# A change to a kernel

A Trainium2 kernel in raw Bass. Each change is traced through the code before it is run; then its result is given, and at the end why.

## The inputs

The reference program's inputs, by name, type and shape:

~~~text
x: float32 [2, 1024, 256]
cond_256: float32 [2, 64]
L0_cond_q_right: float32 [4, 64]
L0_cond_spectral_gate: float32 [1, 1, 1, 64]
L1_cond_Wq: float32 [256, 256]
L1_cond_Wk: float32 [256, 256]
L1_cond_Wv: float32 [256, 256]
L1_cond_Wo: float32 [256, 256]
L1_cond_g1w: float32 [256, 64]
L1_cond_g1b: float32 [256]
L1_cond_b1w: float32 [256, 64]
L1_cond_b1b: float32 [256]
L1_cond_g2w: float32 [256, 64]
L1_cond_g2b: float32 [256]
L1_cond_b2w: float32 [256, 64]
L1_cond_b2b: float32 [256]
L1_cond_gate_w: float32 [1024, 256]
L1_cond_hid_w: float32 [1024, 256]
L1_cond_out_w: float32 [256, 1024]
~~~

## The kernel

This version passes the check below. Parts that the changes do not touch are left out, as marked.

~~~python
import concourse.bass as bass
from concourse import mybir
from contextlib import ExitStack
P = 128
BATCH, SEQ, D = 2, 1024, 256
HEADS, DH = 16, 16
HIDDEN = 1024
QUAT = D // 4
DT = 64
TOK = BATCH * SEQ
NT = TOK // P
CT = 4
CW = CT * P
NCH = NT // CT
BCH = NCH // BATCH
KT = D // P
GH = 4
NG = BATCH * HEADS // GH
LT = SEQ // P
HALF = 512
NHALF = SEQ // HALF
HT_Q = HALF // P
VW = DH + 1
Q_PARTS = ((0, 3), (1, 2), (2, 1))
K_PARTS = (0, 1, 2, 0, 1, 0)
PROD_ROWS = DH * len(K_PARTS)
ALL_ROWS = PROD_ROWS + 3
SLOTS = 3
EB = 3
PR = 8
LEAD = 10
HT = HIDDEN // P
QEPS, NEPS = 1e-8, 1e-6
def build(nc, x, cond, q_right, gate, wq, wk, wv, wo, g1w, g1b, b1w, b1b, g2w, g2b, b2w, b2b,
          gate_w, hid_w, out_w, out):
    f32, f32r, bf16 = mybir.dt.float32, mybir.dt.float32r, mybir.dt.bfloat16
    ALU, ACT, AX = mybir.AluOpType, mybir.ActivationFunctionType, mybir.AxisListType
    ctx = ExitStack()
    with ctx:
        def sb(name, shape, dt, scope=None):
            return (scope or ctx).enter_context(nc.sbuf_tensor(name, shape, dt))
        def sem(name):
            return ctx.enter_context(nc.semaphore(name))
# ... lines 44 to 61 left out
        v_sb = sb("v_sb", [P, NT, HEADS, VW], f32, scope_b)
        q_st = [sb(f"q_st{i}", [P, GH, SEQ], bf16, scope_b) for i in range(SLOTS)]
        k_st = [sb(f"k_st{i}", [P, GH, SEQ], bf16, scope_b) for i in range(SLOTS)]
        scope_p = ExitStack()
        par_rows = sb("par_rows", [15, P], f32, scope_p)
# ... lines 67 to 77 left out
        xs = [sb(f"xs{i}", [P, CT, D], f32, scope_p) for i in range(2)]
        xf = sb("xf", [P, KT, CW], f32, scope_p)
        xn_hi = [sb(f"xn_hi{i}", [P, KT, CW], f32r, scope_p) for i in range(2)]
        xn_lo = [sb(f"xn_lo{i}", [P, KT, CW], f32r, scope_p) for i in range(2)]
        qk_rest = [sb(f"qk_rest{i}", [P, CW], f32, scope_p) for i in range(3)]
        qk_parts = [sb(f"qk_parts{i}", [P, 3, CW], bf16, scope_p) for i in range(4)]
# ... lines 84 to 94 left out
        yn_f = sb("yn_f", [P, KT, CW], f32, scope_b)
        yn_hi = [sb(f"yn_hi{i}", [P, KT, CW], f32r, scope_b) for i in range(BCH)]
        yn_lo = [sb(f"yn_lo{i}", [P, KT, CW], f32r, scope_b) for i in range(BCH)]
        scope_b.close()
        yn_hi += [sb(f"yn_hi{i}", [P, KT, CW], f32r) for i in range(BCH, NCH)]
        yn_lo += [sb(f"yn_lo{i}", [P, KT, CW], f32r) for i in range(BCH, NCH)]
        silu_g = [sb(f"silu_g{i}", [P, CW], f32) for i in range(2)]
        h_f = [sb(f"h_f{i}", [P, CW], f32) for i in range(2)]
        h_hi = [sb(f"h_hi{i}", [P, CW], f32r) for i in range(3)]
        h_lo = [sb(f"h_lo{i}", [P, CW], f32r) for i in range(3)]
        psum = ctx.enter_context(nc.psum_tensor("psum", [P, 8, 512], f32))
        scr_qk = nc.dram_tensor("scr_qk", (2, 3, D, TOK), bf16, kind="Internal").ap()
        scr_max = nc.dram_tensor("scr_max", (NG * NHALF, 3, GH * HALF), bf16, kind="Internal").ap()
        plan, bank_total = {}, [0] * 8
        before = {}
        def plan_tile(key, bank):
            before[key] = bank_total[bank]
            bank_total[bank] += 1
            plan[key] = (len(plan), bank, bank_total[bank])
        def qkv(c):
            return [("QK", c, j) for j in range(4)] + [("V", c, pair) for pair in range(2)]
        NSTEP = NG * NHALF * LT
        UNITS = NG * GH * LT
        GU = GH * LT
        HU = GH * HT_Q
        T_AT = 4
        first_items = ([("max", u) for u in range(HU + T_AT)] + [("T", 0)]
                       + [("max", u) for u in range(HU + T_AT, HU + LEAD)])
        def unit(u):
            half, h, t = u % GU // HU, u % HU // HT_Q, u % HT_Q
            return u // GU, h, half * HT_Q + t
        half_done = NSTEP // BATCH
        placed = {half_done + d: item for d, item in (
            (3, ("a_T", 0, 0)), (5, ("a_T", 0, 1)), (7, ("WO", 0, 0)), (9, ("WO", 0, 1)),
            (11, ("a_T", 1, 0)), (13, ("a_T", 1, 1)), (15, ("WO", 1, 0)), (18, ("WO", 1, 1)),
            (20, ("y_T", 0, 0)), (22, ("y_T", 0, 1)), (30, ("y_T", 1, 0)), (32, ("y_T", 1, 1)))}
        fw_first = half_done + 40
        for r in range(6):
            placed[fw_first + 4 * r] = ("FW", 2 * r)
            placed[fw_first + 4 * r + 1] = ("FW", 2 * r + 1)
        fw_loads = {fw_first - 6: 0} | {fw_first + 4 * r - 2: r for r in range(1, 6)}
        square_steps = {half_done + 9: (0, 0), half_done + 11: (0, 1), half_done + 17: (1, 0), half_done + 20: (1, 1)}
        mean_steps = {half_done + 13: 0, half_done + 22: 1}
        scale_steps = {half_done + 15: 0, half_done + 25: 1}
        def max_items(step):
            items = []
            if step % LT == 1 and step > LT:
                items.append(("O", step // LT - 1))
            if step in placed:
                items.append(placed[step])
            first = HU + LEAD + 2 * step
            if first % HU == T_AT and first // HU - 1 < NG * NHALF:
                items.append(("T", first // HU - 1))
            items += [("max", u) for u in (first, first + 1) if u < UNITS]
            return items
        max_no = {}
        for item in first_items + [i for step in range(NSTEP + 2) for i in max_items(step)]:
            max_no[item] = len(max_no)
        prep = [("x_T", 0), ("W",), ("L0", 0), ("SC", 0), ("x_T", 1), ("L0", 1), ("SC", 1), ("xs_T", 0)]
        prep += qkv(0) + [("xs_T", 1), ("x_T", 2)] + qkv(1)
        prep += [("switch",), ("L0", 2), ("SC", 2), ("x_T", 3), ("L0", 3), ("SC", 3), ("xs_T", 2)]
        tail, pending = qkv(2) + [("xs_T", 3)] + qkv(3), list(first_items)
        for i, what in enumerate(tail):
            prep.append(what)
            take = -(-len(pending) // (len(tail) - i))
            prep += [("item", it) for it in pending[:take]]
            pending = pending[take:]
        ring, width = [0], [8]
        plan_tile(("par",), 7)
        def plan_ring(key):
            plan_tile(key, 8 - width[0] + ring[0] % width[0])
            ring[0] += 1
        before_items = [0] * 8
        for step in prep:
            if step[0] == "switch":
                before_items = list(bank_total)
                width[0], ring[0] = 4, 0
            elif step[0] == "W":
                for i in range(4):
                    plan_ring(("W", i))
            elif step[0] in ("x_T", "L0", "xs_T"):
                for i in range(2):
                    plan_ring((*step, i))
            elif step[0] in ("QK", "V"):
                plan_ring(step)
        prep_total = list(bank_total)
        OUT_LAG = 2
        ffn_units = [(c, ht) for c in range(NCH) for ht in range(HT)]
        fin = ([("F", 0), ("a_T", 2, 0), ("a_T", 2, 1), ("F", 1), ("WO", 2, 0), ("WO", 2, 1), ("F", 2),
                ("a_T", 3, 0), ("a_T", 3, 1), ("SC", 2), ("F", 3), ("WO", 3, 0), ("WO", 3, 1), ("F", 4),
                ("y_T", 2, 0), ("y_T", 2, 1), ("F", 5), ("SC", 3), ("F", 6), ("y_T", 3, 0), ("y_T", 3, 1)]
               + [("F", n) for n in range(7, len(ffn_units) + OUT_LAG)])
        for step in fin:
            if step[0] == "F":
                n = step[1]
                if n < len(ffn_units):
                    plan_ring(("gate", n))
                    plan_ring(("hid", n))
                if n >= OUT_LAG and ffn_units[n - OUT_LAG][1] == HT - 1:
                    for tt in range(CT):
                        plan_tile(("out", ffn_units[n - OUT_LAG][0], tt), tt)
            elif step[0] != "SC":
                plan_ring(step)
        par_loaded = sem("par_loaded")
        cond_loaded = sem("cond_loaded")
        w_loaded = sem("w_loaded")
        x_loaded = [sem(f"x_loaded{c}") for c in range(NCH)]
        f_loaded = sem("f_loaded")
        consts_ready = sem("consts_ready")
        tile_filled = sem("tile_filled")
        evacuated = [sem(f"evacuated{i}") for i in range(8)]
        vector_step = sem("vector_step")
        pool_step = sem("pool_step")
        norms_summed = sem("norms_summed")
        norms_rooted = sem("norms_rooted")
        rot_ready = sem("rot_ready")
        gb_ready = sem("gb_ready")
        w_hi_ready = sem("w_hi_ready")
        ms_ready = sem("ms_ready")
        inv_ready = sem("inv_ready")
        xs_ready = sem("xs_ready")
        xn_hi_ready = sem("xn_hi_ready")
        xn_lo_ready = sem("xn_lo_ready")
        part1_ready = sem("part1_ready")
        part2_ready = sem("part2_ready")
        parts_ready = sem("parts_ready")
        parts_saved = [sem(f"parts_saved{j}") for j in range(4)]
        stack_loaded = [sem(f"stack_loaded{i}") for i in range(SLOTS)]
        max_loaded = [sem(f"max_loaded{i}") for i in range(NHALF * SLOTS)]
        nmax_saved = sem("nmax_saved")
        max_filled = sem("max_filled")
        max_used = sem("max_used")
        nmax_split = sem("nmax_split")
        o_cleared = sem("o_cleared")
        scores_filled = sem("scores_filled")
        exp_done = sem("exp_done")
        pv_done = sem("pv_done")
        o_copied = sem("o_copied")
        at_hi_ready = sem("at_hi_ready")
        squares_done = sem("squares_done")
        x12_ready = sem("x12_ready")
        ys_ready = sem("ys_ready")
        yn_hi_ready = sem("yn_hi_ready")
        yn_lo_ready = sem("yn_lo_ready")
        h_hi_ready = sem("h_hi_ready")
        h_lo_ready = sem("h_lo_ready")
        h_used = sem("h_used")
        stored = sem("stored")
        def wait_filled(eng, *key):
            eng.wait_ge(tile_filled, plan[key][0] + 1)
        def wait_evacuated(eng, *key):
            eng.wait_ge(evacuated[plan[key][1]], plan[key][2])
        def wait_bank(eng, *key):
            if before[key]:
                eng.wait_ge(evacuated[plan[key][1]], before[key])
        def bank_of(*key):
            return psum[:, plan[key][1], :]
        def free_sem(*key):
            return evacuated[plan[key][1]]
        def max_slot(item):
            s = 2 * (max_no[item] % 2)
            return psum[:, s:s + 2, :]
        def e_bank(e):
            return psum[:, 4 + e % EB, :]
        O_BANK = psum[:, 7, :]
        def gb_col(b, norm, off, kt):
            i = 4 * norm + 2 * off + kt
            return gb[:, b, i:i + 1]
        def wait_h_used(eng, n):
            c, ht = ffn_units[n]
            if ht == HT - 1:
                wait_filled(eng, "out", c, CT - 1)
            else:
                eng.wait_ge(h_used, c * (HT - 1) + ht + 1)
        def wait_item(eng, *item):
            eng.wait_ge(max_used, max_no[item] + 1)
        def fw_dst(n, part):
            r, i = n // 2, n % 2
            if r < 4:
                w, half = r // 2, r % 2
                return (fw_hi, fw_lo)[part][:, w, i, half * 512:half * 512 + 512]
            ht = 4 * (r - 4) + 2 * i
            return (fo_hi, fo_lo)[part][:, ht:ht + 2, :].rearrange("p a d -> p (a d)")
        def wait_preparation(eng):
            wait_filled(eng, "V", NCH - 1, 1)
            eng.wait_ge(parts_ready, 4 * NCH)
            for j in range(4):
                eng.wait_ge(parts_saved[j], 16 * NCH)
        block = ctx.enter_context(nc.Block())
        @block.sync
        def _(sp):
# ... lines 286 to 293 left out
            def load_x(c):
                sp.dma_start(x_in[c % 2][:, :, :],
                             x[c // BCH, (c % BCH) * CW:(c % BCH + 1) * CW, :].rearrange("(t p) d -> p t d", p=P)
                             ).then_inc(x_loaded[c], 16)
            load_x(0)
# ... lines 299 to 305 left out
            def save_parts(c):
                for j in range(4):
                    sp.wait_ge(parts_ready, 4 * c + j + 1)
                    ch = (j % 2) * P
                    sp.dma_start(scr_qk[j // 2, :, ch:ch + P, c * CW:(c + 1) * CW].rearrange("a p t -> p a t"),
                                 qk_parts[j][:, :, :]).then_inc(parts_saved[j], 16)
            def load_stack(g):
                b, hg = g // (NG // BATCH), g % (NG // BATCH)
                if g >= SLOTS:
                    sp.wait_ge(pv_done, (g - SLOTS + 1) * NHALF * LT)
                for j in range(4):
                    sp.wait_ge(parts_saved[j], 16 * BCH * (b + 1))
                ch, tok = slice(hg * GH * DH, (hg + 1) * GH * DH), slice(b * SEQ, (b + 1) * SEQ)
                row = 0
                for part, times in Q_PARTS:
                    for _ in range(times):
                        sp.dma_start(q_st[g % SLOTS][row:row + DH, :, :],
                                     scr_qk[0, part, ch, tok].rearrange("(h d) t -> d h t", d=DH)
                                     ).then_inc(stack_loaded[g % SLOTS], 16)
                        row += DH
                for i, part in enumerate(K_PARTS):
                    sp.dma_start(k_st[g % SLOTS][i * DH:(i + 1) * DH, :, :],
                                 scr_qk[1, part, ch, tok].rearrange("(h d) t -> d h t", d=DH)
                                 ).then_inc(stack_loaded[g % SLOTS], 16)
            def load_max(n):
                slot, half = n // NHALF % SLOTS, n % NHALF
                sp.wait_ge(max_used, max_no["T", n] + 1)
                sp.dma_start(scr_max[n].rearrange("a (q l) -> (a q) l", l=P), nmax_t[:, :]).then_inc(nmax_saved, 16)
                sp.wait_ge(nmax_saved, 16 * (n + 1))
                sp.dma_start(q_st[slot][PROD_ROWS:ALL_ROWS, :, half * HALF:(half + 1) * HALF],
                             scr_max[n].rearrange("a (h l) -> a h l", h=GH)
                             ).then_inc(max_loaded[NHALF * slot + half], 16)
            for c in range(2, NCH):
                wait_filled(sp, "x_T", c - 2, 1)
                load_x(c)
            for c in range(BCH):
                save_parts(c)
            load_stack(0)
            save_parts(BCH)
            load_stack(1)
            load_max(0)
            save_parts(BCH + 1)
            load_stack(2)
            for g in range(1, NG):
                if SLOTS <= g + 1 < NG:
                    load_stack(g + 1)
                load_max(NHALF * g - 1)
                load_max(NHALF * g)
            load_max(NHALF * NG - 1)
            for c in range(NCH):
                for tt in range(CT):
                    wait_evacuated(sp, "out", c, tt)
                sp.dma_start(out[c // BCH, (c % BCH) * CW:(c % BCH + 1) * CW, :].rearrange("(t p) d -> p t d", p=P),
                             attn[:, c * CT:(c + 1) * CT, :]).then_inc(stored, 16)
            sp.wait_ge(stored, 16 * NCH)
        @block.gpsimd
        def _(pool):
            nc.gpsimd.memset(neg_half[:, :], -0.5).then_inc(pool_step, 1)
            nc.gpsimd.memset(ident[:, :], 0.0).then_inc(pool_step, 1)
            pool.wait_ge(pool_step, 2)
            nc.gpsimd.affine_select(out=ident[:, :], in_=ident[:, :], compare_op=ALU.not_equal, fill=1.0, base=0,
                                    pattern=[[-1, P]], channel_multiplier=1).then_inc(consts_ready, 1)
            pool.wait_ge(consts_ready, 1)
            nc.gpsimd.tensor_tensor(diag64[:, :], ident[:, 0:QUAT], ident[:, QUAT:P], ALU.add).then_inc(consts_ready, 1)
            nc.gpsimd.tensor_copy(ident_bf[:, :], ident[:, :]).then_inc(consts_ready, 1)
            pool.wait_ge(norms_summed, 1)
            nc.gpsimd.tensor_tensor(small[:, 10:12], small[:, 6:8], neg_half[:, 0:2], ALU.pow).then_inc(norms_rooted, 1)
            nc.gpsimd.memset(v_sb[:, :, :, DH:VW], 1.0).then_inc(consts_ready, 1)
            for i in range(SLOTS):
                pool.wait_ge(consts_ready, 4 + i)
                nc.gpsimd.memset(k_st[i][PROD_ROWS:ALL_ROWS, :, :], 1.0).then_inc(consts_ready, 1)
            pool.wait_ge(consts_ready, 4 + SLOTS)
            def low_part(c):
                for kt in range(KT):
                    pool.wait_ge(xn_hi_ready, KT * c + kt + 1)
                    nc.gpsimd.tensor_tensor(xn_lo[c % 2][:, kt, :], xf[:, kt, :],
                                            xn_hi[c % 2][:, kt, :].bitcast(f32), ALU.subtract
                                            ).then_inc(xn_lo_ready, 1)
            def inverse_root(norm, c):
                pool.wait_ge(ms_ready, NCH * norm + c + 1)
                t = slice(c * CT, (c + 1) * CT)
                nc.gpsimd.tensor_tensor(inv_rms[:, norm, t], ms[:, norm, t], neg_half[:, :], ALU.pow
                                        ).then_inc(inv_ready, 1)
            def third_part(c, j):
                n = 4 * c + j
                pool.wait_ge(part2_ready, n + 1)
                nc.gpsimd.tensor_tensor(qk_parts[j][:, 2, :], qk_rest[n % 3][:, :], qk_parts[j][:, 1, :],
                                        ALU.subtract).then_inc(parts_ready, 1)
            def add_residuals(c):
                t = slice(c * CT, (c + 1) * CT)
                nc.gpsimd.tensor_tensor(x1[:, t, :], x1[:, t, :], attn[:, t, :], ALU.add).then_inc(x12_ready, 1)
            def low_part2(c, kt):
                pool.wait_ge(yn_hi_ready, KT * c + kt + 1)
                nc.gpsimd.tensor_tensor(yn_lo[c][:, kt, :], yn_f[:, kt, :], yn_hi[c][:, kt, :].bitcast(f32),
                                        ALU.subtract).then_inc(yn_lo_ready, 1)
            for step in prep:
                if step[0] == "SC":
                    inverse_root(0, step[1])
                elif step[0] == "xs_T":
                    low_part(step[1])
                elif step[0] == "QK":
                    third_part(step[1], step[2])
            for c in range(BCH):
                inverse_root(1, c)
                for pair in range(2):
                    wait_item(pool, "WO", c, pair)
                pool.wait_ge(squares_done, NT + CT * (c + 1))
                add_residuals(c)
                for kt in range(KT):
                    low_part2(c, kt)
            for step in fin:
                if step[0] == "SC":
                    inverse_root(1, step[1])
                elif step[0] == "WO" and step[2] == 1:
                    c = step[1]
                    for pair in range(2):
                        wait_evacuated(pool, "WO", c, pair)
                    add_residuals(c)
                elif step[0] == "y_T":
                    low_part2(step[1], step[2])
                elif step[0] == "F" and 1 <= step[1] <= len(ffn_units):
                    n = step[1] - 1
                    pool.wait_ge(h_hi_ready, n + 1)
                    nc.gpsimd.tensor_tensor(h_lo[n % 3][:, :], h_f[n % 2][:, :], h_hi[n % 3][:, :].bitcast(f32),
                                            ALU.subtract).then_inc(h_lo_ready, 1)
        @block.scalar
        def _(act):
            def copy_x_t(c):
                for kt in range(KT):
                    wait_filled(act, "x_T", c, kt)
                    if c >= 2 and kt == 0:
                        wait_filled(act, "L0", c - 2, 1)
                    nc.scalar.activation(x_t[c % 2][:, kt, :], bank_of("x_T", c, kt), ACT.Copy
                                         ).then_inc(free_sem("x_T", c, kt), 1)
            def sum_squares(norm, t, src):
                n = norm * NT + t
                if n >= 2:
                    act.wait_ge(squares_done, n - 1)
                nc.scalar.activation(squares[:, n % 2, :], src, ACT.Square, accum_out=sumsq[:, norm, t:t + 1]
                                     ).then_inc(squares_done, 1)
            def copy_x1(c):
                for pair in range(2):
                    t = c * CT + 2 * pair
                    src = bank_of("L0", c, pair).rearrange("p (t d) -> p t d", t=2)
                    wait_filled(act, "L0", c, pair)
                    for i in range(2):
                        sum_squares(0, t + i, src[:, i, :])
                    nc.scalar.activation(x1[:, t:t + 2, :], src, ACT.Copy).then_inc(free_sem("L0", c, pair), 1)
            def norm_affine(norm, c, kt):
                b = c // BCH
                key = ("y_T" if norm else "xs_T", c, kt)
                act.wait_ge(gb_ready, 1)
                if c:
                    act.wait_ge(yn_lo_ready if norm else xn_lo_ready, KT * (c - 1) + kt + 1)
                wait_filled(act, *key)
                nc.scalar.activation((yn_f if norm else xf)[:, kt, :], bank_of(*key), ACT.Identity,
                                     scale=gb_col(b, norm, 0, kt), bias=gb_col(b, norm, 1, kt)
                                     ).then_inc(free_sem(*key), 1)
            def part1(c, j):
                wait_filled(act, "QK", c, j)
                if c:
                    act.wait_ge(parts_saved[j], 16 * c)
                nc.scalar.activation(qk_parts[j][:, 0, :], bank_of("QK", c, j), ACT.Copy,
                                     scale=DH ** -0.5 if j < 2 else 1.0).then_inc(part1_ready, 1)
            def part2(n):
                c, j = n // 4, n % 4
                wait_evacuated(act, "QK", c, j)
                nc.scalar.activation(qk_parts[j][:, 1, :], qk_rest[n % 3][:, :], ACT.Copy).then_inc(part2_ready, 1)
            for step in prep:
                what, rest = step[0], step[1:]
                if what == "x_T":
                    copy_x_t(*rest)
                elif what == "W":
                    for i in range(4):
                        wait_filled(act, "W", i)
                        dst = w_hi[:, i, :, :] if i < 3 else wo_hi[:, :, :]
                        nc.scalar.activation(dst, bank_of("W", i).rearrange("p (k d) -> p k d", k=KT), ACT.Copy
                                             ).then_inc(w_hi_ready, 1)
                elif what == "L0":
                    copy_x1(*rest)
                elif what == "xs_T":
                    for kt in range(KT):
                        norm_affine(0, *rest, kt)
# ... lines 489 to 492 left out
                elif what == "V":
# ... lines 494 to 496 left out
                    if c == 0:
                        act.wait_ge(consts_ready, 4)
                    t = c * CT + 2 * pair
                    wait_filled(act, "V", c, pair)
                    nc.scalar.activation(v_sb[:, t:t + 2, :, 0:DH],
                                         bank_of("V", c, pair).rearrange("p (t h d) -> p t h d", t=2, d=DH),
                                         ACT.Copy).then_inc(free_sem("V", c, pair), 1)
            wait_preparation(act)
            for s in range(NSTEP + 1):
                if s < NSTEP:
                    for h in range(GH):
                        e = GH * s + h
                        act.wait_ge(scores_filled, e + 1)
                        if s >= PR // GH and h == 0:
                            act.wait_ge(pv_done, s - PR // GH + 1)
                        nc.scalar.activation(prob[e % PR][:, :], e_bank(e), ACT.Exp).then_inc(exp_done, 1)
                if s and s % LT == 0:
                    o = s // LT - 1
                    act.wait_ge(pv_done, s)
# ... lines 516 to 534 left out
            def high_hidden(n):
                wait_evacuated(act, "hid", n)
                if n >= 3:
                    wait_h_used(act, n - 3)
                nc.scalar.activation(h_hi[n % 3][:, :], h_f[n % 2][:, :], ACT.Copy).then_inc(h_hi_ready, 1)
# ... lines 540 to 563 left out
        def _(dve):
            steps = [0]
            def link(ins):
                steps[0] += 1
                ins.then_inc(vector_step, 1)
                dve.wait_ge(vector_step, steps[0])
# ... lines 570 to 589 left out
            def r(k):
                return right[:, :, k:k + 1]
            for k, (a, b, op) in enumerate(((1, 2, ALU.add), (3, 2, ALU.subtract), (1, 3, ALU.subtract),
                                            (2, 1, ALU.subtract))):
                last = nc.vector.tensor_tensor(tmp[:, :, k:k + 1], r(a), r(b), op)
            link(last)
            nc.vector.scalar_tensor_tensor(out=cross[:, :, 0:1], in0=tmp[:, :, 0:1], scalar=-1.0, in1=r(3),
                                           op0=ALU.mult, op1=ALU.subtract)
            link(nc.vector.tensor_tensor(cross[:, :, 1:4], tmp[:, :, 1:4], r(0).to_broadcast([P, KT, 3]), ALU.add))
            link(nc.vector.tensor_scalar(small[:, 48:56], small[:, 40:48], small[:, 21:22], None, ALU.mult))
            link(nc.vector.scalar_tensor_tensor(out=small[:, 56:64], in0=small[:, 24:32], scalar=small[:, 20:21],
                                                in1=small[:, 48:56], op0=ALU.mult, op1=ALU.add))
            dve.wait_ge(consts_ready, 2)
            rot_blocks = rot[:, :, :].rearrange("p t (k c) -> p (t k) c", c=QUAT)
            link(nc.vector.tensor_tensor(rot_blocks, diag64[:, :].unsqueeze(1).to_broadcast([P, 8, QUAT]),
# ... lines 605 to 616 left out
            def mean_squares(norm, c):
                t = slice(c * CT, (c + 1) * CT)
                nc.vector.tensor_scalar(ms[:, norm, t], sumsq[:, norm, t], 1.0 / D, NEPS, ALU.mult, ALU.add
                                        ).then_inc(ms_ready, 1)
            def scale_tokens(norm, c, src, dst, ready):
                dve.wait_ge(inv_ready, NCH * norm + c + 1)
                for i in range(CT):
                    n = c * CT + i
                    last = nc.vector.tensor_scalar(dst[:, i, :], src[:, n, :], inv_rms[:, norm, n:n + 1], None,
                                                   ALU.mult)
                last.then_inc(ready, 1)
            def item_of_max_slot(item):
                what, n = item[0], item[1]
                slot = max_slot(item)
                dve.wait_ge(max_filled, max_no[item] + 1)
                if what == "max":
                    b, h, t = n // HU % 2, n % HU // HT_Q, n % HT_Q
                    nc.vector.tensor_reduce(out=nmax[:, b, h, t:t + 1], in_=slot, axis=AX.XY, op=ALU.max,
                                            negate=True).then_inc(max_used, 1)
                    if n % HU == HU - 1:
                        all_max = nmax[:, b, :, :].rearrange("p h t -> p (h t)")
                        dve.wait_ge(max_used, max_no[item] + 1)
                        link(nc.vector.tensor_copy(nmax_parts[:, 0, :], all_max))
                        link(nc.vector.tensor_tensor(nmax_rest[:, :], all_max, nmax_parts[:, 0, :], ALU.subtract))
                        link(nc.vector.tensor_copy(nmax_parts[:, 1, :], nmax_rest[:, :]))
                        nc.vector.tensor_tensor(nmax_parts[:, 2, :], nmax_rest[:, :], nmax_parts[:, 1, :],
                                                ALU.subtract).then_inc(nmax_split, 1)
                elif what == "T":
                    if n:
                        dve.wait_ge(nmax_saved, 16 * n)
                    nc.vector.tensor_copy(nmax_t[:, :], slot[0:3 * HU, 0, 0:P // 2].bitcast(bf16)).then_inc(max_used, 1)
                elif what == "O":
                    o = slot[:, 0, :].rearrange("p (t h d) -> p t h d", t=CT, h=GH)
                    g, half = n // NHALF, n % NHALF
                    b, hg = g // (NG // BATCH), g % (NG // BATCH)
                    t = b * LT + half * CT
                    if n:
                        wait_item(dve, "O", n - 1)
                    link(nc.vector.reciprocal(rsum[:, :, :, :], o[:, :, :, DH:VW]))
                    nc.vector.tensor_tensor(
                        attn[:, t:t + CT, hg * GH * DH:(hg + 1) * GH * DH].rearrange("p t (h d) -> p t h d", d=DH),
                        o[:, :, :, 0:DH], rsum[:, :, :, :].to_broadcast([P, CT, GH, DH]), ALU.mult
                    ).then_inc(max_used, 1)
                elif what == "a_T":
                    kt = item[2]
                    link(nc.vector.tensor_copy(at_hi[:, kt, :], slot[:, 0, :]))
                    nc.vector.tensor_tensor(at_lo[:, kt, :], slot[:, 0, :], at_hi[:, kt, :].bitcast(f32), ALU.subtract
                                            ).then_inc(max_used, 1)
                elif what == "FW":
                    link(nc.vector.tensor_copy(fw_dst(n, 0), slot[:, 0, :]))
                    nc.vector.tensor_tensor(fw_dst(n, 1), slot[:, 0, :], fw_dst(n, 0).bitcast(f32), ALU.subtract
                                            ).then_inc(max_used, 1)
                elif what == "WO":
                    t = n * CT + 2 * item[2]
                    nc.vector.tensor_tensor(attn[:, t:t + 2, :], slot[:, 0, :].rearrange("p (t d) -> p t d", t=2),
                                            x1[:, t:t + 2, :], ALU.add).then_inc(max_used, 1)
                else:
                    kt = item[2]
                    if n:
                        dve.wait_ge(yn_lo_ready, KT * (n - 1) + kt + 1)
                    nc.vector.tensor_scalar(yn_f[:, kt, :], slot[:, 0, :], gb_col(n // BCH, 1, 0, kt),
                                            gb_col(n // BCH, 1, 1, kt), ALU.mult, ALU.add).then_inc(max_used, 1)
                    wait_item(dve, *item)
                    nc.vector.tensor_copy(yn_hi[n][:, kt, :], yn_f[:, kt, :]).then_inc(yn_hi_ready, 1)
            for step in prep:
                what, rest = step[0], step[1:]
                if what == "W":
                    for i in range(4):
                        dve.wait_ge(w_hi_ready, i + 1)
                        hi, lo = (w_hi[:, i, :, :], w_lo[:, i, :, :]) if i < 3 else (wo_hi[:, :, :], wo_lo[:, :, :])
                        nc.vector.tensor_tensor(lo, bank_of("W", i).rearrange("p (k d) -> p k d", k=KT),
                                                hi.bitcast(f32), ALU.subtract).then_inc(free_sem("W", i), 1)
                elif what == "SC":
                    c = rest[0]
                    for pair in range(2):
                        wait_evacuated(dve, "L0", c, pair)
                    mean_squares(0, c)
                    if c >= 2:
                        wait_filled(dve, "xs_T", c - 2, 1)
                    scale_tokens(0, c, x1, xs[c % 2], xs_ready)
                elif what == "xs_T":
                    c = rest[0]
                    if c >= 2:
                        wait_filled(dve, "V", c - 2, 1)
                    for kt in range(KT):
                        wait_evacuated(dve, "xs_T", c, kt)
                        nc.vector.tensor_copy(xn_hi[c % 2][:, kt, :], xf[:, kt, :]).then_inc(xn_hi_ready, 1)
                elif what == "QK":
                    c, j = rest
                    n = 4 * c + j
                    dve.wait_ge(part1_ready, n + 1)
                    if n >= 3:
                        dve.wait_ge(parts_ready, n - 2)
                    nc.vector.scalar_tensor_tensor(out=qk_rest[n % 3][:, :], in0=bank_of("QK", c, j),
                                                   scalar=DH ** -0.5 if j < 2 else 1.0,
                                                   in1=qk_parts[j][:, 0, :], op0=ALU.mult, op1=ALU.subtract
                                                   ).then_inc(free_sem("QK", c, j), 1)
                elif what == "item":
                    item_of_max_slot(rest[0])
            if prep_total[7]:
                dve.wait_ge(evacuated[7], prep_total[7])
            nc.vector.memset(O_BANK, 0.0).then_inc(o_cleared, 1)
            wait_preparation(dve)
            for s in range(NSTEP + 2):
                for item in max_items(s):
                    item_of_max_slot(item)
                if s in mean_steps:
                    c = mean_steps[s]
                    dve.wait_ge(squares_done, NT + CT * (c + 1))
                    mean_squares(1, c)
                if s in scale_steps:
                    scale_tokens(1, scale_steps[s], attn, xs2, ys_ready)
            for step in fin:
                what, rest = step[0], step[1:]
                if what == "a_T":
                    c, kt = rest
                    dve.wait_ge(at_hi_ready, KT * (c - BCH) + kt + 1)
                    nc.vector.tensor_tensor(at_lo[:, kt, :], bank_of("a_T", c, kt), at_hi[:, kt, :].bitcast(f32),
                                            ALU.subtract).then_inc(free_sem("a_T", c, kt), 1)
                    continue
                if what == "WO":
                    c, pair = rest
                    t = c * CT + 2 * pair
                    wait_filled(dve, "WO", c, pair)
                    nc.vector.tensor_tensor(attn[:, t:t + 2, :], bank_of("WO", c, pair).rearrange("p (t d) -> p t d", t=2),
                                            x1[:, t:t + 2, :], ALU.add).then_inc(free_sem("WO", c, pair), 1)
                    continue
                if what == "SC":
                    c = rest[0]
                    dve.wait_ge(squares_done, NT + CT * (c + 1))
                    mean_squares(1, c)
                    scale_tokens(1, c, attn, xs2, ys_ready)
                    continue
                if what == "y_T":
                    c, kt = rest
                    wait_evacuated(dve, "y_T", c, kt)
                    nc.vector.tensor_copy(yn_hi[c][:, kt, :], yn_f[:, kt, :]).then_inc(yn_hi_ready, 1)
                    continue
                n = rest[0]
                if n < len(ffn_units):
# ... lines 757 to 760 left out
                    nc.vector.tensor_tensor(h_f[n % 2][:, :], bank_of("hid", n), silu_g[n % 2][:, :], ALU.mult
                                            ).then_inc(free_sem("hid", n), 1)
                if n >= OUT_LAG and ffn_units[n - OUT_LAG][1] == HT - 1:
                    c = ffn_units[n - OUT_LAG][0]
                    dve.wait_ge(x12_ready, c + 1)
# ... lines 766 to 770 left out
        def _(pe):
            def blocks(dst, srcs):
                for i, src in enumerate(srcs):
                    last = nc.tensor.transpose(dst[:, i * P:(i + 1) * P], src, ident[:, :])
                return last
            def transposes(key, srcs):
                wait_bank(pe, *key)
                blocks(bank_of(*key), srcs).then_inc(tile_filled, 1)
            def a_blocks(c, kt):
                return [attn[:, c * CT + t, kt * P:(kt + 1) * P] for t in range(CT)]
            def y_blocks(kt):
                return [xs2[:, t, kt * P:(kt + 1) * P] for t in range(CT)]
            def project_out(dst, pair):
                for i in range(2):
                    t = slice((2 * pair + i) * P, (2 * pair + i + 1) * P)
                    last = split_product(dst[:, i * D:(i + 1) * D],
                                         [(at_hi[:, kt, t], at_lo[:, kt, t]) for kt in range(KT)],
                                         [(wo_hi[:, kt, :], wo_lo[:, kt, :]) for kt in range(KT)])
                return last
            def split_product(dst, stationary, moving, first=True, last=True):
                passes = [(s, m) for (sh, sl), (mh, ml) in zip(stationary, moving)
                          for s, m in ((sl, mh), (sh, ml), (sh, mh))]
                for i, (s, m) in enumerate(passes):
                    ins = nc.tensor.matmul(dst, s, m, start=first and i == 0, stop=last and i == len(passes) - 1)
                return ins
            pe.wait_ge(consts_ready, 1)
            pe.wait_ge(par_loaded, 16 * 10)
            nc.tensor.transpose(bank_of("par")[:, 0:15], par_rows[:, :], ident[0:15, 0:15]).then_inc(tile_filled, 1)
            def qkv_ready(c):
                if c == 0:
                    for i in range(3):
                        wait_evacuated(pe, "W", i)
                for kt in range(KT):
                    wait_evacuated(pe, "xs_T", c, kt)
                pe.wait_ge(xn_lo_ready, KT * (c + 1))
            def operands_loaded(g):
                pe.wait_ge(stack_loaded[g % SLOTS], 16 * 2 * len(K_PARTS) * (g // SLOTS + 1))
            def do_item(item):
                what, n = item[0], item[1]
                slot = max_slot(item)
                if max_no[item] >= 2:
                    pe.wait_ge(max_used, max_no[item] - 1)
                else:
                    for i in range(4):
                        pe.wait_ge(evacuated[i], before_items[i])
                    pe.wait_ge(consts_ready, 3)
                if what == "max":
                    g, h, lt = unit(n)
                    if n % GU == 0:
                        operands_loaded(g)
                    for half in range(SEQ // 512):
                        last = nc.tensor.matmul(slot[:, half, :], q_st[g % SLOTS][0:PROD_ROWS, h, lt * P:(lt + 1) * P],
                                                k_st[g % SLOTS][0:PROD_ROWS, h, half * 512:(half + 1) * 512],
                                                start=True, stop=True)
                elif what == "T":
                    pe.wait_ge(nmax_split, n + 1)
                    last = nc.tensor.transpose(slot[0:3 * HU, 0, 0:P // 2].bitcast(bf16),
                                               nmax_parts[:, :, :].rearrange("p a q -> p (a q)"), ident_bf[:, :])
                elif what == "O":
                    pe.wait_ge(o_copied, n + 1)
                    last = blocks(slot[:, 0, :], [ot[:, t * P:(t + 1) * P] for t in range(CT)])
                elif what == "a_T":
                    last = blocks(slot[:, 0, :], a_blocks(n, item[2]))
                elif what == "WO":
                    wait_item(pe, "a_T", n, 1)
                    last = project_out(slot[:, 0, :], item[2])
                elif what == "y_T":
                    pe.wait_ge(ys_ready, n + 1)
                    last = blocks(slot[:, 0, :], y_blocks(item[2]))
                else:
                    r, i = n // 2, n % 2
                    pe.wait_ge(f_loaded, 16 * (r + 1))
                    if r < 4:
                        srcs = [f_raw[:, t, i * P:(i + 1) * P] for t in range(CT)]
                    else:
                        raw = f_raw[:, :, :].rearrange("p a d -> p (a d)").rearrange("p (t n) -> p t n", t=KT)
                        srcs = [raw[:, t, (2 * i + a) * P:(2 * i + a + 1) * P] for a in range(2) for t in range(KT)]
                    last = blocks(slot[:, 0, :], srcs)
                last.then_inc(max_filled, 1)
            def scores(s, h):
                g, half, kt = s // (NHALF * LT), s // LT % NHALF, s % LT
                e = GH * s + h
                if e >= EB:
                    pe.wait_ge(exp_done, e - EB + 1)
                if s % LT == 0 and h == 0:
                    pe.wait_ge(max_loaded[NHALF * (g % SLOTS) + half], 16 * (g // SLOTS + 1))
                nc.tensor.matmul(e_bank(e), k_st[g % SLOTS][0:ALL_ROWS, h, kt * P:(kt + 1) * P],
                                 q_st[g % SLOTS][0:ALL_ROWS, h, half * HALF:(half + 1) * HALF],
                                 start=True, stop=True).then_inc(scores_filled, 1)
            def values(s):
# ... lines 861 to 871 left out
                last.then_inc(pv_done, 1)
            for step in prep:
                what, rest = step[0], step[1:]
                if what == "x_T":
                    c = rest[0]
                    pe.wait_ge(x_loaded[c], 16)
                    for kt in range(KT):
                        transposes(("x_T", c, kt), [x_in[c % 2][:, t, kt * P:(kt + 1) * P] for t in range(CT)])
                elif what == "W":
                    pe.wait_ge(w_loaded, 16 * 4)
                    for i in range(4):
                        transposes(("W", i), [w_raw[:, i, t, kt * P:(kt + 1) * P]
                                              for kt in range(KT) for t in range(KT)])
                elif what == "L0":
                    c = rest[0]
                    if c == 0:
                        pe.wait_ge(rot_ready, 1)
                    for kt in range(KT):
                        wait_evacuated(pe, "x_T", c, kt)
                    for pair in range(2):
                        wait_bank(pe, "L0", c, pair)
                        for i in range(2):
                            t = 2 * pair + i
                            for kt in range(KT):
                                last = nc.tensor.matmul(bank_of("L0", c, pair)[:, i * D:(i + 1) * D],
                                                        x_t[c % 2][:, kt, t * P:(t + 1) * P], rot[:, kt, :],
                                                        start=kt == 0, stop=kt == KT - 1)
                        last.then_inc(tile_filled, 1)
                elif what == "xs_T":
                    c = rest[0]
                    pe.wait_ge(xs_ready, c + 1)
                    for kt in range(KT):
                        transposes(("xs_T", c, kt), [xs[c % 2][:, t, kt * P:(kt + 1) * P] for t in range(CT)])
                elif what == "QK":
                    c, j = rest
                    if j == 0:
                        qkv_ready(c)
                    hi, lo = xn_hi[c % 2], xn_lo[c % 2]
                    cols = slice((j % 2) * P, (j % 2 + 1) * P)
                    wait_bank(pe, "QK", c, j)
                    split_product(bank_of("QK", c, j),
                                  [(w_hi[:, j // 2, kt, cols], w_lo[:, j // 2, kt, cols]) for kt in range(KT)],
                                  [(hi[:, kt, :], lo[:, kt, :]) for kt in range(KT)]).then_inc(tile_filled, 1)
                elif what == "V":
                    c, pair = rest
                    hi, lo = xn_hi[c % 2], xn_lo[c % 2]
                    wait_bank(pe, "V", c, pair)
                    for i in range(2):
                        t = slice((2 * pair + i) * P, (2 * pair + i + 1) * P)
                        last = split_product(bank_of("V", c, pair)[:, i * D:(i + 1) * D],
                                             [(hi[:, kt, t], lo[:, kt, t]) for kt in range(KT)],
                                             [(w_hi[:, 2, kt, :], w_lo[:, 2, kt, :]) for kt in range(KT)])
                    last.then_inc(tile_filled, 1)
                elif what == "item":
                    do_item(rest[0])
            for i in range(4, 8):
                pe.wait_ge(evacuated[i], prep_total[i])
            pe.wait_ge(consts_ready, 4 + SLOTS)
            for s in range(NSTEP + 2):
                if s < NSTEP:
                    for h in range(GH - 1):
                        scores(s, h)
                items = max_items(s)
                for item in items[:-1]:
                    do_item(item)
                if 1 <= s <= NSTEP:
                    values(s - 1)
                if s < NSTEP:
                    scores(s, GH - 1)
                for item in items[-1:]:
                    do_item(item)
            pe.wait_ge(max_used, len(max_no))
            pe.wait_ge(exp_done, GH * NSTEP)
            pe.wait_ge(o_copied, NG * NHALF)
            for step in fin:
                what, rest = step[0], step[1:]
                if what == "a_T":
                    transposes(("a_T", *rest), a_blocks(*rest))
                    continue
                if what == "WO":
                    c, pair = rest
                    for kt in range(KT):
                        wait_evacuated(pe, "a_T", c, kt)
                    wait_bank(pe, "WO", c, pair)
                    project_out(bank_of("WO", c, pair), pair).then_inc(tile_filled, 1)
                    continue
                if what == "y_T":
                    c, kt = rest
                    pe.wait_ge(ys_ready, c + 1)
                    transposes(("y_T", c, kt), y_blocks(kt))
                    continue
                if what != "F":
                    continue
                n = rest[0]
                if n < len(ffn_units):
                    c, ht = ffn_units[n]
                    if ht == 0:
                        pe.wait_ge(yn_lo_ready, KT * (c + 1))
# ... lines 970 to 990 left out
NAMES = ["x", "cond_256", "L0_cond_q_right", "L0_cond_spectral_gate", "L1_cond_Wq", "L1_cond_Wk", "L1_cond_Wv",
         "L1_cond_Wo", "L1_cond_g1w", "L1_cond_g1b", "L1_cond_b1w", "L1_cond_b1b", "L1_cond_g2w", "L1_cond_g2b",
         "L1_cond_b2w", "L1_cond_b2b", "L1_cond_gate_w", "L1_cond_hid_w", "L1_cond_out_w"]
def kernel(**inputs):
# ... lines 995 to 1000 left out
    for name in NAMES:
        a = _np.ascontiguousarray(inputs[name])
        arrays[f"in_{name}"] = a
        args.append(nc.dram_tensor(f"in_{name}", a.shape, _mybir.dt.from_np(a.dtype), kind="ExternalInput").ap())
    args.append(nc.dram_tensor("out_x", (BATCH, SEQ, D), _mybir.dt.float32, kind="ExternalOutput").ap())
# ... lines 1006 to 1009 left out
~~~

## The check

Each version is built for the chip and then run in the instruction-level simulator with its race detector on. The run must end, and the outputs must be finite and agree with the reference within bounds. A version can fail by a data race, a semaphore race, a deadlock, NaN or inf, wrong values, a read of memory that it has not written, or a refusal by the build. The simulator fills memory that was never written with NaN and refuses most reads of bytes that still belong to an earlier tile. The race detector takes semaphore waits and drains, with what follows from them, as order. Queue order serves between TensorE's matmuls and transposes, except in the row-tile case below; on another engine it does not order a compute instruction's write after an earlier compute instruction's read, whatever the distance. It also counts as data races, when nothing orders them, two engines on one PSUM bank and 32-partition quadrant, reads included; two matmuls from different row tiles of one tiling mode into one bank and quadrant; and two Pool instructions in which different Q7 cores both read or both write the same 16 partitions, the cores being counted from each operand's start partition. A wait on an engine's compute instruction covers its earlier compute instructions. Most reads of SBUF or PSUM bytes last written under another tensor's name are refused, padding included.

## Change 1, to the kernel above

~~~diff
--- before.py
+++ after.py
@@ -151,8 +151,8 @@
         for item in first_items + [i for step in range(NSTEP + 2) for i in max_items(step)]:
             max_no[item] = len(max_no)
         prep = [("x_T", 0), ("W",), ("L0", 0), ("SC", 0), ("x_T", 1), ("L0", 1), ("SC", 1), ("xs_T", 0)]
-        prep += qkv(0) + [("xs_T", 1), ("x_T", 2)] + qkv(1)
-        prep += [("switch",), ("L0", 2), ("SC", 2), ("x_T", 3), ("L0", 3), ("SC", 3), ("xs_T", 2)]
+        prep += [("x_T", 2), ("L0", 2), ("xs_T", 1)] + qkv(0)[:2] + [("SC", 2)] + qkv(0)[2:] + qkv(1)
+        prep += [("switch",), ("xs_T", 2), ("x_T", 3), ("L0", 3), ("SC", 3)]
         tail, pending = qkv(2) + [("xs_T", 3)] + qkv(3), list(first_items)
         for i, what in enumerate(tail):
             prep.append(what)
@@ -225,6 +225,7 @@
         max_filled = sem("max_filled")
         max_used = sem("max_used")
         nmax_split = sem("nmax_split")
+        ones_ready = sem("ones_ready")
         o_cleared = sem("o_cleared")
         scores_filled = sem("scores_filled")
         exp_done = sem("exp_done")
@@ -371,10 +372,6 @@
             pool.wait_ge(norms_summed, 1)
             nc.gpsimd.tensor_tensor(small[:, 10:12], small[:, 6:8], neg_half[:, 0:2], ALU.pow).then_inc(norms_rooted, 1)
             nc.gpsimd.memset(v_sb[:, :, :, DH:VW], 1.0).then_inc(consts_ready, 1)
-            for i in range(SLOTS):
-                pool.wait_ge(consts_ready, 4 + i)
-                nc.gpsimd.memset(k_st[i][PROD_ROWS:ALL_ROWS, :, :], 1.0).then_inc(consts_ready, 1)
-            pool.wait_ge(consts_ready, 4 + SLOTS)
             def low_part(c):
                 for kt in range(KT):
                     pool.wait_ge(xn_hi_ready, KT * c + kt + 1)
@@ -401,10 +398,11 @@
             for step in prep:
                 if step[0] == "SC":
                     inverse_root(0, step[1])
-                elif step[0] == "xs_T":
+                elif step[0] == "xs_T" and step[1] >= BCH:
                     low_part(step[1])
                 elif step[0] == "QK":
                     third_part(step[1], step[2])
+            pool.wait_ge(consts_ready, 4)
             for c in range(BCH):
                 inverse_root(1, c)
                 for pair in range(2):
@@ -701,6 +699,11 @@
                     for kt in range(KT):
                         wait_evacuated(dve, "xs_T", c, kt)
                         nc.vector.tensor_copy(xn_hi[c % 2][:, kt, :], xf[:, kt, :]).then_inc(xn_hi_ready, 1)
+                        if c < BCH:
+                            dve.wait_ge(xn_hi_ready, KT * c + kt + 1)
+                            nc.vector.tensor_tensor(xn_lo[c % 2][:, kt, :], xf[:, kt, :],
+                                                    xn_hi[c % 2][:, kt, :].bitcast(f32), ALU.subtract
+                                                    ).then_inc(xn_lo_ready, 1)
                 elif what == "QK":
                     c, j = rest
                     n = 4 * c + j
@@ -711,6 +714,9 @@
                                                    scalar=DH ** -0.5 if j < 2 else 1.0,
                                                    in1=qk_parts[j][:, 0, :], op0=ALU.mult, op1=ALU.subtract
                                                    ).then_inc(free_sem("QK", c, j), 1)
+                elif what == "V" and rest[1] == 1 and rest[0] < BCH:
+                    for i in ((0, 1), (2,))[rest[0]]:
+                        nc.vector.memset(k_st[i][PROD_ROWS:ALL_ROWS, :, :], 1.0).then_inc(ones_ready, 1)
                 elif what == "item":
                     item_of_max_slot(rest[0])
             if prep_total[7]:
@@ -926,7 +932,7 @@
                     do_item(rest[0])
             for i in range(4, 8):
                 pe.wait_ge(evacuated[i], prep_total[i])
-            pe.wait_ge(consts_ready, 4 + SLOTS)
+            pe.wait_ge(ones_ready, SLOTS)
             for s in range(NSTEP + 2):
                 if s < NSTEP:
                     for h in range(GH - 1):
~~~

### Trace

**Step 1. The diff, hunk by hunk.**
- `prep`: x_T 2 and L0 2 move ahead of xs_T 1. xs_T 1 moves ahead of QK 0, and SC 2 goes between QK(0,1) and QK(0,2). After the switch the order is xs_T 2, x_T 3, L0 3, SC 3. This touches banks, `plan`, `before`, `xs`, `x_t`, `xf`, `xn_hi`.
- A new semaphore, `ones_ready`.
- Pool loses the three `k_st` memsets and their `consts_ready` waits.
- Pool runs `low_part` only for c >= 2 and gains `pool.wait_ge(consts_ready, 4)` after prep.
- Vector writes `xn_lo` for c = 0, 1 and increments `xn_lo_ready`.
- Vector memsets `k_st[0]`, `k_st[1]` at V(0,1) and `k_st[2]` at V(1,1), rows 96 to 98.
- TensorE waits `ones_ready` >= 3 instead of `consts_ready` >= 7.

**Step 2. Bank plan before the switch.** The width is 8:
- x_T0 0,1; W 2-5; L0 0 6,7 (par first on 7)
- x_T1 0,1; L0 1 2,3; xs_T0 4,5
- x_T2 6,7; L0 2 0,1; xs_T1 2,3
- QK0 4,5,6,7; V0 0,1; QK1 2,3,4,5; V1 6,7

`plan` and the TensorE loop walk the same `prep`, so the `tile_filled` numbers match issue order. `wait_bank` makes each fill wait for all earlier evacuations of its bank, so on bank 6 the increments by ScalarE (L0, x_T2), Vector (QK(0,2)) and ScalarE (V(1,0)) form one chain. No evacuation semaphore has unordered writers.

**Step 3. Bank plan after the switch.** The width is 4: xs_T2 4,5; x_T3 6,7; L0 3 4,5; QK2 6,7,4,5; V2 6,7; xs_T3 4,5; QK3 6,7,4,5; V3 6,7. Banks 0 to 3 are left alone, and `before_items` is taken at the switch (bank 0: four tiles), so the first two items wait for every evacuation there. The tail still has 13 steps, so the items are spread as before.

**Step 4. Does SC 2 in the middle of QK 0 close a cycle?** Vector, after QK(0,0) and QK(0,1), does `mean_squares` (`ms_ready` 3) and waits `inv_ready` >= 3. Pool reaches `inverse_root(0, 2)` after `third_part(0,1)`, which waits `part2_ready` >= 2. ScalarE's placement of `part2` is left out (lines 489 to 492, 494 to 496). Even if it trails by one or two QK steps, it needs QK(0,2) or QK(0,3) filled. Those use banks 6 and 7, whose last owner is x_T2, evacuated by ScalarE earlier. V(0,0) would need bank 0, freed by ScalarE's L0 2. `part1` at c = 0 has no `parts_saved` wait. None of these needs Vector past SC 2, and `part2(1)` needs the evacuation of QK(0,1), which Vector issued already. The chain is finite.

**Step 5. Buffers moved by the new order.**
- `x_in[0]`: `load_x(2)` waits for x_T(0,1) filled.
- `x_t[0]`: `copy_x_t(2)` waits for L0(0,1) filled; that tile comes earlier on TensorE.
- `sumsq`: L0 chunks stay in order 0,1,2,3, so `squares_done` counts hold. SC 2 waits for both L0 2 evacuations, which cover the earlier Square instructions.
- `xs[0]`: SC 2 waits for xs_T(0,1) filled; `xs[1]` at SC 3 waits for xs_T(1,1) filled. TensorE's xs_T 2 waits `xs_ready` 3.

After the switch, Vector at xs_T 2 waits for ScalarE's evacuation, which needs TensorE's xs_T 2. That needs SC 2 (done) and banks 4,5 (QK(1,2), QK(1,3), evacuated before by Vector). SC 3 then needs L0 3, reached by ScalarE after xs_T 2 and x_T 3. Pool does `low_part(2)`, then `inverse_root(0, 3)`. No wait points backwards.

**Step 6. The new `xn_lo` on Vector.** For c = 0, kt = 0: the copy to `xn_hi[0]` makes `xn_hi_ready` 1, the wait for 1 follows, and the subtract makes `xn_lo_ready` 1. The last is c = 1, kt = 1, which gives 4. The read after write on one engine has its semaphore, as the Trainium skill's VectorE page asks. Both SBUF inputs start at partition 0, and the output dtype is what Vector already writes for `w_lo`.

Is `xf` overwritten early? `norm_affine(0,1,kt)` waits `xn_lo_ready` >= kt+1, and c = 2 waits for 3 and 4, so both Vector reads are over. At c = 3 it waits for 5 and 6, which Pool supplies.

**Step 7. Two engines increment `xn_lo_ready`.** Could Pool's fifth come before Vector's fourth? Pool waits `xn_hi_ready` >= 5, incremented by a Vector copy placed after the subtract that gives 4, and a wait on an engine's compute instruction covers its earlier compute instructions. The increments are totally ordered. Pool's write of `xn_lo[0]` is thereby also after Vector's old write, and after TensorE's V 0, since Vector waited for V(0,1) filled.

**Step 8. A new same-engine write after read.** Vector reads `xn_hi[0]` in the chunk 0 subtract and writes `xn_hi[0]` at chunk 2. Queue order would not serve. However, `wait_filled(dve, "V", 0, 1)` sits between them, and TensorE had waited `xn_lo_ready` >= 2 in `qkv_ready(0)`. For c = 3, V(1,1) carries `xn_lo_ready` >= 4. Both are ordered.

**Step 9. TensorE's operands.** `qkv_ready(1)` waits for 4, which covers `xn_hi[1]`, `xn_lo[1]`. Moving xs_T 1 early touches only index 1, while chunk 0 uses index 0.

**Step 10. The ones rows.** `k_st[i][96:99]` has 3 partitions from 96, legal for a memset. The stack DMAs write rows 0 to 95, so they are disjoint. The "max" matmuls read rows 0 to 95 only. The first reader of row 96 on is `scores`, after `ones_ready` >= 3. The increments are 2 at V(0,1) and 1 at V(1,1), total 3, all from Vector, before its prep ends. All three slots are filled, and no load rewrites those rows.

**Step 11. What went with the removed Pool block.** `consts_ready` now ends at 4. Printed waits are 1, 2, 3 and 4, all reachable. TensorE's old wait for 7 also covered the ones column of `v_sb`. ScalarE waits `consts_ready` >= 4 before its first V copy, and TensorE waits for all evacuations of banks 6 and 7, where V3 is; the memset follows by transitivity. Pool's later writes into reused space come after its own wait for 4. Its next instructions span all partitions from 0, so each Q7 core keeps its 16. `neg_half` was covered by `pool_step` >= 2.

**Step 12. Reused space.** Buffers over the prep scope are guarded by `wait_preparation`: V(3,1) filled implies `xn_lo_ready` 8, hence every `xf` reader. Buffers over `v_sb` and `q_st` come after TensorE phases that waited `ones_ready`. The `values` body and parts of the kernel are left out; nothing printed points to a wait above 4.

**Step 13. Weighing.** No fault stands. The riskiest new access is Vector's subtract sharing `xf`, `xn_hi` and `xn_lo_ready` with Pool's later ones; it is closed by `pool.wait_ge(xn_hi_ready, KT * c + kt + 1)` and `wait_filled(dve, "V", c - 2, 1)`. The remaining doubt is the unseen `part2` placement. The forecast is that this version passes.

Verdict before the run: it passes the check (chance of passing: 88 in 100).

### Result

The version passed the check.

## Why change 1 passed

A near version failed with a data race:

~~~text
RaceCondition: Serialization hazard (Pool instruction with Q7 core 6 writing SBUF partitions 96-111 then Pool instruction with Q7 core 0 writing SBUF partitions 96-111): the earlier instruction is Pool instruction #19 and engine Pool is only synchronized with Pool instructions through #17 when the current instruction issues; two Q7 cores both reading, or both writing, the same 16 SBUF partitions at the same time can corrupt data and hang the Pool engine (seen on trn2 hardware). Make the Pool engine wait for the earlier instruction's completion before it issues the current one.
Earlier instruction:
[cut]
~~~

From that version to this one:

~~~diff
--- before.py
+++ after.py
@@ -226,4 +226,5 @@
         max_used = sem("max_used")
         nmax_split = sem("nmax_split")
+        ones_ready = sem("ones_ready")
         o_cleared = sem("o_cleared")
         scores_filled = sem("scores_filled")
@@ -372,7 +373,4 @@
             nc.gpsimd.tensor_tensor(small[:, 10:12], small[:, 6:8], neg_half[:, 0:2], ALU.pow).then_inc(norms_rooted, 1)
             nc.gpsimd.memset(v_sb[:, :, :, DH:VW], 1.0).then_inc(consts_ready, 1)
-            def ones_rows(i):
-                pool.wait_ge(consts_ready, 4 + i)
-                nc.gpsimd.memset(k_st[i][PROD_ROWS:ALL_ROWS, :, :], 1.0).then_inc(consts_ready, 1)
             def low_part(c):
                 for kt in range(KT):
@@ -405,7 +403,5 @@
                 elif step[0] == "QK":
                     third_part(step[1], step[2])
-                elif step[0] == "V" and step[2] == 1 and step[1] < SLOTS:
-                    ones_rows(step[1])
-            pool.wait_ge(consts_ready, 4 + SLOTS)
+            pool.wait_ge(consts_ready, 4)
             for c in range(BCH):
                 inverse_root(1, c)
@@ -719,4 +715,7 @@
                                                    in1=qk_parts[j][:, 0, :], op0=ALU.mult, op1=ALU.subtract
                                                    ).then_inc(free_sem("QK", c, j), 1)
+                elif what == "V" and rest[1] == 1 and rest[0] < BCH:
+                    for i in ((0, 1), (2,))[rest[0]]:
+                        nc.vector.memset(k_st[i][PROD_ROWS:ALL_ROWS, :, :], 1.0).then_inc(ones_ready, 1)
                 elif what == "item":
                     item_of_max_slot(rest[0])
@@ -934,5 +933,5 @@
             for i in range(4, 8):
                 pe.wait_ge(evacuated[i], prep_total[i])
-            pe.wait_ge(consts_ready, 4 + SLOTS)
+            pe.wait_ge(ones_ready, SLOTS)
             for s in range(NSTEP + 2):
                 if s < NSTEP:
~~~

The easiest place to break was the ones rows of `k_st`. `PROD_ROWS` is 96, and a Pool operand's cores are counted from its start partition. A Pool memset there makes core 0 write partitions 96-111, while a Pool instruction starting at partition 0 uses core 6 for them. The message states the rule: Pool must wait for the earlier instruction's completion.

The near version called `ones_rows` inside Pool's `prep` loop. Its only wait, `pool.wait_ge(consts_ready, 4 + i)`, covered constants and earlier ones memsets, not the `third_part` just issued. The message shows that gap: core 6, then core 0, with instruction #19 outstanding and synchronization only through #17. The pair is likely a `third_part` and the ones memset after it; the message names neither.

This version writes the rows with `nc.vector.memset(k_st[i][PROD_ROWS:ALL_ROWS, :, :], 1.0).then_inc(ones_ready, 1)`. Every printed Pool operand now starts at partition 0. TensorE's `pe.wait_ge(ones_ready, SLOTS)` needs 2 + 1 = 3 increments, all from Vector, before `scores` reads row 96. The original kernel kept the memsets on Pool, but waited for 4 before them, for each one before the next, and for 7 after them.

On a chip. No chip run of this version is shown, and a pass in the simulator leaves that open.

The trace in hindsight. Steps 10 and 11 decided it: three rows from partition 96 now belong to Vector, and Pool's instructions "span all partitions from 0, so each Q7 core keeps its 16". Step 13 ranked the `xn_lo` hand-over as riskier; the near run broke at the ones rows instead, which step 11 had closed. Recounted and correct: four tiles on bank 0 at the switch, 13 tail steps, `xn_lo_ready` 4 and then 8, `consts_ready` ending at 4.



Step 4 rested on the unseen placement of `part2`, and step 12 on the unseen `values` body and other left-out lines; the pass settles both doubts for the simulator.

To carry over. When a Pool instruction whose operand starts at a partition other than 0 is moved among full-width Pool instructions, recount the Q7 cores from its start partition and look for a wait on its immediate Pool neighbours' completion, before and after it. If it moves to another engine, check that the readers' wait moves to the new semaphore with the full count.
